# A change to a kernel

A Trainium2 kernel in Tile. Each change is traced through the code before it is run; then its result is given, and at the end why.

## The inputs

The reference program's inputs, by name, type and shape:

~~~text
x: float32 [64, 1024, 14, 14]
L0_conv_w1: float32 [256, 1024, 1, 1]
L0_conv_b1: float32 [256]
L0_conv_g1: float32 [256]
L0_conv_be1: float32 [256]
L0_conv_w2: float32 [256, 256, 3, 3]
L0_conv_b2: float32 [256]
L0_conv_g2: float32 [256]
L0_conv_be2: float32 [256]
L0_conv_w3: float32 [1024, 256, 1, 1]
L0_conv_b3: float32 [1024]
L0_conv_g3: float32 [1024]
L0_conv_be3: float32 [1024]
L0_conv_residual_scale: float32 [1]
L1_conv_w1: float32 [256, 1024, 1, 1]
L1_conv_b1: float32 [256]
L1_conv_g1: float32 [256]
L1_conv_be1: float32 [256]
L1_conv_w2: float32 [256, 256, 3, 3]
L1_conv_b2: float32 [256]
L1_conv_g2: float32 [256]
L1_conv_be2: float32 [256]
L1_conv_w3: float32 [1024, 256, 1, 1]
L1_conv_b3: float32 [1024]
L1_conv_g3: float32 [1024]
L1_conv_be3: float32 [1024]
L1_conv_residual_scale: float32 [1]
~~~

## The kernel

This version passes the check below. Parts that the changes do not touch are left out, as marked.

~~~python
import itertools
from contextlib import ExitStack
from functools import partial
import concourse.bass as bass
import concourse.tile as tile
from concourse import masks, mybir
from concourse._compat import with_exitstack
FP = mybir.dt.float32
AF = mybir.ActivationFunctionType
ALU = mybir.AluOpType
P = 128
N, C, H, W = 64, 1024, 14, 14
HW = H * W
M = 256
CS = C // P
MS = M // P
G = 2
T = N // G
PX = G * HW
WH = W // 2
EPS = 1e-5
NPX = N * HW
CH = 2
NZT = 6
FIRST, LAST = 12, 1
RUN = 3 * P
STEP = 4 * RUN
STEPS = (NPX - (FIRST + LAST) * CH * P) // STEP
LAG = 14
GI = 8
NG = N // GI
GPX = GI * HW
RT, NF = 4, 6
LINE = GI * W
BUFS = dict(ua=3, ub=3, t=2, r=4, sums=3, diffs=4, v=3, ls=3, f=2)
PARTS = 5
FOUR = 0, 2, 3, 4, 5
NKS = [4 if i in FOUR else 5 for i in range(NF)]
NK = max(NKS)
D1D2, D0, D3, D1, D2 = range(5)
SUM, DIFF, D0M2, D3M1 = range(4)
ODD, EVEN = range(2)
COLUMNS = "odd", "even"
B1, G1, BE1, B2, G2, BE2 = (MS * i for i in range(6))
B3, G3, BE3 = (6 * MS + CS * i for i in range(3))
RS = 6 * MS + 3 * CS
NPAR = RS + 1
@with_exitstack
def bottlenecks(ctx: ExitStack, tc: tile.TileContext, x, w1s, w2s, w3s, pars, out):
    nc = tc.nc
    keep = ctx.enter_context(tc.tile_pool(name="keep", bufs=1))
    small = ctx.enter_context(tc.tile_pool(name="small", bufs=2))
    dram = ctx.enter_context(tc.tile_pool(name="dram", bufs=1, space=bass.MemoryType.DRAM))
    y_all = keep.tile([P, MS, NPX], FP, tag="y", name="y")
    y_grp = y_all.rearrange("p s (g h l) -> p s g h l", g=NG, h=H)
    mids = [dram.tile([P, CS * PX], FP, tag=f"mid{t}", name=f"mid{t}") for t in range(T)]
    us = [
        [dram.tile([P, MS, MS, NKS[i], P], FP, tag=f"u{b}_{i}", name=f"u{b}_{i}") for i in range(NF)]
        for b in range(2)
    ]
    def two(t, s):
        j = t % (GI // G)
        return y_grp[:, s, t // (GI // G), :, j * G * W : (j + 1) * G * W]
    class Psum:
        def __init__(self, scope, cycle, **bufs):
            self.pool = scope.enter_context(tc.tile_pool(name="psum", bufs=1, space=bass.MemoryType.PSUM))
            self.cycle, self.bufs = itertools.cycle(cycle), bufs
        def tile(self, n=PX, tag=None):
            tag = tag or next(self.cycle)
            return self.pool.tile([P, 512], FP, tag=tag, name=tag, bufs=self.bufs.get(tag, 1))[:, :n]
    def load_x(pool, b, t, parts=1):
        xt = pool.tile([P, CS, PX], FP, tag="x", name=f"x_{b}_{t}")
        n = CS // parts
        for i in range(parts):
            nc.sync.dma_start(
                out=xt[:, i * n : (i + 1) * n, :].rearrange("p s f -> p (s f)"),
                in_=(x[t] if b == 0 else mids[t])[:, i * n * PX : (i + 1) * n * PX],
            )
        return xt
    def load_w1(pool, b, queue):
        w = pool.tile([P, MS, 2, CS // 2, P], FP, tag="w1", name=f"w1_{b}")
        for h in range(2):
            for o in range(MS):
                queue.dma_start(out=w[:, o, h], in_=w1s[b][:, o, h])
        return w
    def sums_tile(pool, n):
        return pool.tile([P, n, 4 * CS // 2 * P], FP, tag="ws", name="ws")
    def combine(a, s):
        s = s.rearrange("p (i s m) -> p i s m", i=4, m=P)
        s = [s[:, i] for i in range(4)]
        tc.keep_in_program_order(nc.vector.tensor_add(s[0], a[1][0], a[1][1]))
        nc.vector.tensor_sub(s[1], s[0], a[0][0])
        tc.keep_in_program_order(nc.vector.tensor_sub(s[2], a[0][0], a[1][0]))
        nc.vector.tensor_sub(s[3], a[0][1], s[1])
        return a, s
    def combine_w1(w, s):
        return combine([[w[:, o, h] for h in range(2)] for o in range(MS)], s)
    def combine_w3(w, s):
        n = CS // 2
        return combine([[w[:, k, o * n : (o + 1) * n] for k in range(MS)] for o in range(2)], s)
    def load_w3(pool, b):
        w = pool.tile([P, MS, CS, P], FP, tag="w3", name=f"w3_{b}")
        nc.sync.dma_start(out=w, in_=w3s[b])
        return w
    def matmul(*args, **kw):
        tc.keep_in_program_order(nc.tensor.matmul(*args, **kw))
    def filters(eng, b, s, o, spare, pinned=False):
        first, second = spare
        w, n = 3 * P, NK * P
        g = first[:, : 3 * w].rearrange("p (r m) -> p r m", r=3)
        even, quad = first[:, 3 * w : 4 * w], first[:, 4 * w : 5 * w]
        rest, twice = first[:, 5 * w + n :], second[:, 4 * n : 4 * n + w]
        nc.sync.dma_start(out=g, in_=w2s[b][:, s, o])
        yield
        def scaled(to, v, by):
            eng.tensor_scalar(to, v, by, None, ALU.mult)
        ins = eng.tensor_tensor(even, g[:, 0], g[:, 2], ALU.add)
        if pinned:
            tc.keep_in_program_order(ins)
        scaled(quad, g[:, 2], 4.0)
        eng.tensor_tensor(quad, quad, g[:, 0], ALU.add)
        scaled(twice, g[:, 1], 2.0)
        parts = {
            0: (g[:, 0], None, None, 1.0 / 4),
            1: (even, g[:, 1], ALU.add, -1.0 / 6),
            2: (even, g[:, 1], ALU.subtract, -1.0 / 6),
            3: (quad, twice, ALU.add, 1.0 / 24),
            4: (quad, twice, ALU.subtract, 1.0 / 24),
            5: (g[:, 2], None, None, 1.0),
        }
        for i, (row, more, op, by) in parts.items():
            u = second[:, (i - 1) * n :] if more is not None else first[:, 3 * w :][:, (2 * w if i == 0 else 0) :]
            u = u[:, : NKS[i] * P].rearrange("p (k m) -> p k m", k=NKS[i])
            if more is not None:
                v = rest[:, :w]
                eng.tensor_tensor(v, row, more, op)
                row = v
            if i in FOUR:
                r0, r1, r2 = (row[:, k * P : (k + 1) * P] for k in range(3))
                ends = rest[:, w : w + P]
                eng.tensor_tensor(ends, r0, r2, ALU.add)
                eng.tensor_tensor(u[:, SUM], ends, r1, ALU.add)
                eng.tensor_tensor(u[:, DIFF], ends, r1, ALU.subtract)
                scaled(u[:, SUM : DIFF + 1], u[:, SUM : DIFF + 1], 0.5 * by)
                scaled(u[:, D0M2], r0, -by)
                scaled(u[:, D3M1], r2, by)
            else:
                row = row.rearrange("p (k m) -> p k m", k=3)
                scaled(u[:, D0 : D3 + 1], row[:, 0::2], by)
                scaled(u[:, D1D2], row[:, 1], by)
                eng.tensor_tensor(
                    u[:, D1 : D2 + 1], u[:, D0 : D3 + 1], u[:, D1D2 : D1D2 + 1].to_broadcast([P, 2, P]), ALU.subtract
                )
            nc.gpsimd.dma_start(out=us[b][i][:, s, o], in_=u)
            yield
    class Seven:
        def bank(self, tag):
            return self.psum.tile(self.n, self.prefix + tag)
        def p1(self):
            self.y = self.bank("y")
            yield from self.product(self.y, self.a[0][0], self.b[0][0], True)
            self.after1()
        def p2(self):
            self.x = self.bank("x")
            yield from self.product(self.x, self.a[0][1], self.b[1][0], True)
            self.after2()
        def p3(self):
            yield from self.product(self.p, self.s[3], self.b[1][1], False)
            self.after3()
        def p4(self):
            yield from self.product(self.y, self.a[1][1], self.t4, False)
            self.after4()
        def p5(self):
            self.p = self.bank("p")
            yield from self.product(self.p, self.s[0], self.t1, True)
            self.after5()
        def p6(self):
            yield from self.product(self.y, self.s[1], self.t2, False)
            self.after6()
        def p7(self):
            yield from self.product(self.y, self.s[2], self.t3, False)
            self.after7()
        def last(self):
            yield from self.p3()
            yield from self.p4()
    def stream(items):
        before = None
        for now in items:
            yield from now.p1()
            if before is not None:
                yield from before.last()
            yield from now.p6()
            if before is not None:
                before.end()
            yield from now.p2()
            yield from now.p5()
            yield from now.p7()
            before = now
        yield from before.last()
        before.end()
    def act(*args, **kw):
        tc.keep_in_program_order(nc.scalar.activation(*args, **kw))
    class Conv1(Seven):
        prefix = "a"
        def __init__(self, psum, pool, xs, ts, w1, par, stats):
            self.psum, self.pool, self.ts, self.par, self.stats = psum, pool, ts, par, stats
            self.a, self.s = w1
            self.n = n = len(xs) * PX // 2
            px = [slice(0, n)] * 2 if len(xs) == 2 else [slice(0, n), slice(n, 2 * n)]
            self.b = [
                [xt[:, h * CS // 2 : (h + 1) * CS // 2, p] for xt, p in zip((xs[0], xs[-1]), px)] for h in range(2)
            ]
        def sum(self, i):
            return self.pool.tile([P, CS // 2, self.n], FP, tag=f"at{i}", name=f"at{i}")
        def product(self, bank, w, b, start):
            n = CS // 2
            for i in range(n):
                matmul(bank, w[:, i, :], b[:, i, :], start=start and i == 0, stop=i == n - 1, skip_group_check=True)
                yield
        def saved(self, tag):
            v = self.pool.tile([P, self.n], FP, tag=tag, name=tag)
            act(v, self.y, AF.Copy)
            return v
        def last(self):
            yield from self.p4()
            yield from self.p3()
        def end(self):
            if self.ts[-1] == T - 1 - len(self.ts):
                summarize(self.stats, T // 2 - 1, T - len(self.ts), PX)
        def result(self, o, i, bank, more=None):
            bias = self.par[:, B1 + o : B1 + o + 1]
            if len(self.ts) == 2:
                y = whole = two(self.ts[i], o)
            else:
                whole = two(self.ts[0], o)
                y = whole[:, i * H // 2 : (i + 1) * H // 2]
            ps, more = (v and v.rearrange("p (h l) -> p h l", l=G * W) for v in (bank, more))
            if more is None:
                act(y, ps, AF.Identity, bias=bias)
            else:
                nc.vector.scalar_tensor_tensor(y, ps, bias, more, ALU.add, ALU.add)
            if len(self.ts) == 2 or o != i:
                nc.vector.bn_stats(self.stats[:, o, self.ts[i % len(self.ts)], :], whole)
        def after1(self):
            self.u1 = self.saved("au1")
            self.t1, self.t2, self.t3 = (self.sum(i) for i in range(1, 4))
            nc.vector.tensor_sub(self.t3, self.b[1][1], self.b[0][1])
            nc.vector.tensor_add(self.t2, self.t3, self.b[0][0])
            nc.vector.tensor_sub(self.t1, self.b[0][1], self.b[0][0])
        def after2(self):
            self.result(0, 0, self.x, self.u1)
        def after3(self):
            self.result(0, 1, self.p, self.u2)
        def after4(self):
            self.result(1, 0, self.y)
        def after5(self):
            pass
        def after6(self):
            self.u2 = self.saved("au2")
            self.t4 = self.sum(4)
            nc.vector.tensor_sub(self.t4, self.b[1][0], self.t2)
        def after7(self):
            self.result(1, 1, self.p, self.saved("au3"))
    def column_sums(pool, ys, n):
        sums = []
        for i in range(4):
            v = pool.tile([P, n], FP, tag=f"ct{i}", name=f"ct{i}", bufs=2 if i > 1 else 1)
            sums.append(v.rearrange("p (h l) -> p h l", l=G * W))
        t1, t2, t3, t4 = sums
        nc.vector.tensor_sub(t3, ys[1][1], ys[0][1])
        nc.vector.tensor_add(t2, t3, ys[0][0])
        nc.vector.tensor_sub(t1, ys[0][1], ys[0][0])
        nc.vector.tensor_sub(t4, ys[1][0], t2)
        return sums
    class Conv3(Seven):
        prefix = "c"
        def __init__(self, psum, pool, xt, q, n, ys, sums, w3, aff, to):
            self.psum, self.pool, self.xt, self.n = psum, pool, xt, n
            self.o, self.to = (q, q + CS // 2), to
            (a, s), (self.scale, self.shift) = w3, aff
            self.a, self.s = [[w[:, q] for w in row] for row in a], [w[:, q] for w in s]
            self.b, (self.t1, self.t2, self.t3, self.t4) = ys, sums
            self.u12 = pool.tile([P, 2 * n], FP, tag="cu12", name="cu12", bufs=2)
        def product(self, bank, w, b, start):
            matmul(
                bank.rearrange("p (h l) -> p h l", l=G * W), w, b, start=start, stop=True, skip_group_check=True
            )
            yield
        def saved(self, v, row):
            o = self.o[row]
            act(v, self.y, AF.Identity, scale=self.scale[:, o : o + 1])
            return v
        def part(self, row, i):
            return self.xt[:, self.o[row], i * self.n : (i + 1) * self.n]
        def add(self, row, i, bank):
            o, v = self.o[row], self.part(row, i)
            nc.vector.scalar_tensor_tensor(v, bank, self.scale[:, o : o + 1], v, ALU.mult, ALU.add)
        def relu(self, row):
            o = self.o[row]
            v = self.xt[:, o, :]
            act(v, v, AF.Relu, bias=self.shift[:, o : o + 1])
        def after1(self):
            self.saved(self.u12[:, : self.n], 0)
        def after6(self):
            self.saved(self.u12[:, self.n :], 0)
        def after2(self):
            self.add(0, 0, self.x)
        def after5(self):
            self.add(1, 1, self.p)
        def after7(self):
            u3 = self.saved(self.pool.tile([P, self.n], FP, tag="cu3", name="cu3", bufs=2), 1)
            nc.gpsimd.tensor_add(self.part(1, 1), self.part(1, 1), u3)
        def after3(self):
            self.add(0, 1, self.p)
            v = self.xt[:, self.o[0], :]
            nc.gpsimd.tensor_add(v, v, self.u12)
        def after4(self):
            self.add(1, 0, self.y)
        def end(self):
            for row in range(2):
                self.relu(row)
            if self.to is not None:
                nc.scalar.dma_start(out=self.to, in_=self.xt.rearrange("p s f -> p (s f)"))
    class Conv3Pair(Conv3):
        def part(self, row, i):
            return self.xt[i][:, self.o[row], :]
        def after3(self):
            self.add(0, 1, self.p)
            for i in range(2):
                v = self.part(0, i)
                nc.gpsimd.tensor_add(v, v, self.u12[:, i * self.n : (i + 1) * self.n])
        def end(self):
            for i in range(2):
                o, v = self.o[0], self.part(0, i)
                act(v, v, AF.Relu, bias=self.shift[:, o : o + 1])
        def go_out(self):
            for i in range(2):
                o, v = self.o[1], self.part(1, i)
                tc.keep_in_program_order(
                    nc.vector.tensor_scalar(v, v, self.shift[:, o : o + 1], 0.0, ALU.add, ALU.max)
                )
            q, step = self.o[0], CS // 2
            for i in range(2):
                nc.sync.dma_start(
                    out=self.to[i].rearrange("p (s f) -> p s f", s=CS)[:, q::step, :], in_=self.xt[i][:, q::step, :]
                )
    def plain_conv1(psum, t, xt, a, par, stats):
        banks = [psum.tile() for o in range(MS)]
        for h in range(2):
            for o, ps in enumerate(banks):
                for s in range(CS // 2):
                    matmul(ps, a[o][h][:, s], xt[:, h * CS // 2 + s], start=h + s == 0, stop=h + s == CS // 2)
        for o, ps in enumerate(banks):
            y = two(t, o)
            nc.scalar.activation(
                y, ps.rearrange("p (h l) -> p h l", h=H), AF.Identity, bias=par[:, B1 + o : B1 + o + 1]
            )
            nc.vector.bn_stats(stats[:, o, t, :], y)
    def norm(s, y, aff, act=nc.scalar.activation):
        scale, shift = aff
        act(y, y, AF.Relu, bias=shift[:, s : s + 1], scale=scale[:, s : s + 1])
    def norm_vector(s, y, aff):
        scale, shift = aff
        nc.vector.tensor_scalar(y, y, scale[:, s : s + 1], shift[:, s : s + 1], ALU.mult, ALU.add)
        nc.vector.tensor_scalar(y, y, 0.0, None, ALU.max)
    def conv2(psum, pool, b, par, aff, stats):
        order = (1, 2), (3, 4), (NF - 1, 0)
        pairs = [(g, p) for g in range(NG) for p in order]
        each = list(itertools.product(range(MS), range(MS)))
        for tag in COLUMNS * 2:
            n = MS * RT * GI * WH
            matmul(psum.tile(n, tag), ident, ident[:, :1].to_broadcast([P, n]), start=True, stop=True)
        full = RT - 1
        moments = small.tile([P, MS, 2, NG - 2], FP, tag="moments", name="moments")
        center = small.tile([P, MS], FP, tag="center", name="center")
        first_stats = pool.tile([P, MS, PARTS, nc.vector.BN_STATS_DIM], FP, tag="first_stats", name="first_stats")
        idle = pool.tile([P, GPX], FP, tag="idle", name="idle")
        def rows(g, s, k, first, end):
            return y_grp[:, s, g, 4 * first + k - 1 : 4 * end + k - 4 : 4, :]
        def new(tag, tiles=RT):
            v = pool.tile([P, MS * RT * LINE], FP, tag=tag, name=tag, bufs=BUFS.get(tag, 1))
            return v[:, : MS * tiles * LINE].rearrange("p (s r l) -> p s r l", s=MS, r=tiles)
        def last(to, g, k, by, s=slice(0, MS)):
            nc.scalar.activation(to[:, s, RT - 1, :], y_grp[:, s, g, 4 * (RT - 1) + k - 1, :], AF.Copy, scale=by)
        def stt(to, a, by, c):
            nc.vector.scalar_tensor_tensor(to, a, by, c, ALU.mult, ALU.add)
        def combine(g, pair, between=None):
            ra, rb = (new("r", full if pair[0] == 3 else RT) for i in range(2))
            def ready(i, r):
                lines = (full if i in (3, 4) else RT) * GI
                r = r.rearrange("p s r (i w) -> p s (r i) w", i=GI)
                def half(tag):
                    return pool.tile([P, MS, RT * GI, WH], FP, tag=tag, name=tag, bufs=BUFS[tag])[:, :, :lines]
                sums, diffs = half("sums"), None
                nc.vector.tensor_add(sums, r[:, :, :, WH:], r[:, :, :, :WH])
                if i in FOUR:
                    diffs = half("diffs")
                    nc.gpsimd.tensor_sub(diffs, r[:, :, :, :WH], r[:, :, :, WH:])
                    v = pool.tile([P, MS * RT * GI * W], FP, tag="v", name="v", bufs=BUFS["v"])
# ... lines 400 to 409 left out
                for tag, a, e in (("ua", 0, 1), ("ub", 1, NKS[i])):
                    n = MS * MS * (NK - 1 if a else 1) * P
                    v = pool.tile([P, n], FP, tag=tag, name=tag, bufs=BUFS[tag])
# ... lines 413 to 457 left out
        class Products:
            def __init__(self, i, lines, r, sums, diffs, u, first):
                self.i, self.lines, self.n = i, lines, lines * WH
                self.r, self.sums, self.diffs, self.u, self.first = r, sums, diffs, u, first
                self.four = i in FOUR
            def bank(self, tag):
                return psum.tile(MS * self.n, tag).rearrange("p (o n) -> p o n", o=MS)
            def filter(self, s, o, k):
                return self.u[1][:, s, o, k - 1] if k else self.u[0][:, s, o, 0]
            def whole(self, tag, k, v):
                to = self.bank(tag)
                for o, s in each:
                    matmul(
                        to[:, o], self.filter(s, o, k), v[:, s].rearrange("p l c -> p (l c)"),
                        start=(s == 0), stop=(s == MS - 1),
                    )
                return to
            def biased(self, to, m):
                for v in to:
                    if self.i == 1:
                        for o in range(MS):
                            nc.scalar.activation(v[:, o], m[:, o], AF.Identity, bias=par[:, B2 + o : B2 + o + 1])
                    else:
                        nc.scalar.activation(v, m, AF.Copy)
            def later(self, k, v, op):
                l = self.whole("l", k, v)
                ls = pool.tile([P, MS * RT * GI * WH], FP, tag="ls", name="ls", bufs=BUFS["ls"])
                self.ls, self.op = ls[:, : MS * self.n].rearrange("p (o n) -> p o n", o=MS), op
                self.biased([self.ls], l)
            def start(self):
                self.ls = None
                self.banks = {q: self.bank(COLUMNS[q]) for q in (EVEN, ODD)}
                if not self.first:
                    self.biased(self.banks.values(), self.whole("m", 0, self.sums))
            def middle(self):
                if self.four:
                    self.later(DIFF, self.diffs, ALU.subtract)
# ... lines 495 to 516 left out
            def column(self, q, v=None):
                v = self.banks[q] if v is None else v
                return v.rearrange("p o (l c) -> p (o l) c", c=WH)
            def add(self, q, to, v):
                nc.vector.tensor_tensor(to, v, self.column(q, self.ls), ALU.add if q == EVEN else self.op)
        def half(f, q):
            return f.rearrange("p o r (i q c) -> p q (o r i) c", i=GI, q=2)[:, q]
        def outputs(c):
            f = new("f", c.lines // GI)
            for q in c.banks:
                c.add(q, half(f, q), c.column(q))
            return f
        def finish():
# ... lines 530 to 532 left out
                def stat(k, lines):
                    if to is not None:
                        for o in range(MS):
                            nc.vector.bn_stats(to[:, o, k, :], lines[:, o])
# ... lines 537 to 584 left out
            yield
        def entry(half, count, mean, var):
            to = stats[:, :, 0, 3 * half : 3 * half + 3]
            nc.vector.memset(to[:, :, 0], float(count))
            nc.vector.tensor_copy(to[:, :, 1], mean)
            nc.vector.tensor_scalar(to[:, :, 2], var, float(count), None, ALU.mult)
        def begin():
            mv = small.tile([P, MS, nc.vector.BN_AGGR_DIM], FP, tag="mv_first", name="mv_first")
            for o in range(MS):
                nc.vector.bn_aggr(mv[:, o, :], first_stats[:, o].rearrange("p t f -> p (t f)"))
            nc.vector.tensor_scalar(center, mv[:, :, 0], -1.0, None, ALU.mult)
            entry(0, GPX, mv[:, :, 0], mv[:, :, 1])
        def moment(g, o, k):
            act(
                idle, y_all[:, o, g * GPX : (g + 1) * GPX], (AF.Identity, AF.Square)[k], bias=center[:, o : o + 1],
                accum_out=moments[:, o, k, g - 1 : g],
            )
        def merge():
            n = GPX * (NG - 2)
            m = small.tile([P, MS, 2], FP, tag="m12", name="m12")
            for o in range(MS):
                nc.vector.tensor_reduce(m[:, o], moments[:, o], mybir.AxisListType.X, ALU.add)
            nc.vector.tensor_scalar(m, m, 1.0 / n, None, ALU.mult)
            var = small.tile([P, MS], FP, tag="m12var", name="m12var")
            nc.vector.tensor_mul(var, m[:, :, 0], m[:, :, 0])
            nc.vector.tensor_sub(var, m[:, :, 1], var)
            nc.vector.tensor_sub(m[:, :, 0], m[:, :, 0], center)
            entry(1, n, m[:, :, 0], var)
        top = 8
        norm(0, y_grp[:, 0, 0], aff)
        norm_vector(1, y_grp[:, 1, 0, :top], aff)
        def items():
            for g, pair in pairs:
                first = (g, pair) == pairs[0]
                for item in combine(g, pair, partial(norm, 1, y_grp[:, 1, 0, top:], aff) if first else None):
                    yield item
        def long_work(g, k):
            if g + 1 < NG and k in (1, 2):
                norm(k - 1, y_grp[:, k - 1, g + 1], aff, act)
                return
            i = (0, None, None, 1, 2, 3)[k] if g + 1 < NG else k
            if g > 1 and i < 4:
                moment(g - 1, i // 2, i % 2)
# ... lines 628 to 647 left out
    def conv3(psum, t, o, w3):
        ps = psum.tile()
        for s in range(MS):
            matmul(
                ps.rearrange("p (h l) -> p h l", h=H), w3[:, s, o, :], two(t, s), start=(s == 0), stop=(s == MS - 1)
            )
        return ps
    def gram(psum, pool, homes, aff, less, beside):
        g0, g1 = psum.tile(M + 1, "cp"), psum.tile(P + 1, "ap")
        zts = [pool.tile([P, CH, M + 1], FP, tag=f"zt{i}", name=f"zt{i}") for i in range(NZT)]
# ... lines 658 to 667 left out
        def spread(k):
            x = homes[k % 2][:, : MS * STEP].rearrange("p (s j f) -> p s j f", s=MS, j=4)
            for i, j in itertools.product(range(4), range(4)):
                queue = nc.gpsimd if (4 * i + j) % 8 in (2, 5, 7) else nc.sync
                a = start + k * STEP + i * RUN
                queue.dma_start(out=x[32 * i : 32 * i + 32, :, j], in_=y_all[32 * j : 32 * j + 32, :, a : a + RUN])
            return x.rearrange("p s j f -> p (s j) f")
        def by_tensor(a):
            tp = psum.tile(CH * M)
# ... lines 677 to 687 left out
        def by_vector(x, i):
            zt = next(zts)
            tc.keep_in_program_order(
                nc.vector.transpose(
                    zt[:, :, :M].rearrange("p b (n c) -> p b n c", c=32),
                    x[:, :, i * CH * 32 : (i + 1) * CH * 32].rearrange("p n (b r) -> p b n r", r=32),
                )
            )
            return zt
        def pairs():
            for i in range(FIRST):
                yield by_tensor(i * CH * P)
            for k in range(STEPS):
                x = ready.pop(0)
                for i in range(RUN // (CH * 32)):
                    yield by_vector(x, i)
                if k + 2 < STEPS:
                    ready.append(spread(k + 2))
            for i in range(LAST):
                yield by_tensor(NPX - (LAST - i) * CH * P)
        ready = [spread(k) for k in range(2)]
        total = NPX // (CH * P)
        before = None
        for k, zt in enumerate(itertools.chain(pairs(), (None,))):
            if before is not None:
                for c in range(CH):
                    first, last = k == 1 and c == 0, k == total and c == CH - 1
                    matmul(g0, before[:, c, 0:P], before[:, c, :], start=first, stop=last)
                    matmul(g1, before[:, c, P:M], before[:, c, P:], start=first, stop=last)
            before = zt
            if k in beside:
                beside[k]()
        return g0, g1
    def conv3_stats(psum, one, grams, w3, mv):
        g0p, g1p = grams
        g0 = one.tile([P, M + 1], FP, tag="g0", name="g0")
        g1 = one.tile([P, P + 1], FP, tag="g1", name="g1")
        off = one.tile([P, P], FP, tag="goff", name="goff")
        nc.vector.tensor_scalar(g0, g0p, 1.0 / NPX, None, ALU.mult)
        nc.scalar.activation(g1, g1p, AF.Copy, scale=1.0 / NPX)
        nc.vector.tensor_scalar(off, g0[:, P:M], 2.0, None, ALU.mult)
        means = g0[:, M:], g1[:, P:]
        quad = psum.tile(2 * CS, "ax").rearrange("p (o k) -> p o k", k=2)
        ones = one.tile([P, 1], FP, tag="ones", name="ones")
        nc.vector.memset(ones, 1.0)
        half = CS // 2
        q = one.tile([P, MS, C], FP, tag="q", name="q")
        for h in range(2):
            cols = slice(h * half, (h + 1) * half)
            t0, t1 = psum.tile(half * P), psum.tile(half * P)
            matmul(t0, g0[:, 0:P], w3[:, 0, cols, :], start=True, stop=True)
            matmul(t1, off, w3[:, 0, cols, :], start=True, stop=False)
            matmul(t1, g1[:, 0:P], w3[:, 1, cols, :], start=False, stop=True)
            qs = [q[:, s, h * half * P : (h + 1) * half * P] for s in range(MS)]
            for s, t in ((0, t0), (1, t1)):
                nc.vector.tensor_mul(qs[s], t, w3[:, s, cols, :].rearrange("p o c -> p (o c)"))
            nc.vector.tensor_add(qs[0], qs[0], qs[1])
        for o in range(CS):
            for s in range(MS):
                matmul(quad[:, o, 0:1], w3[:, s, o, :], means[s], start=(s == 0), stop=(s == MS - 1))
        for o in range(CS):
            matmul(quad[:, o, 1:2], q[:, 0, o * P : (o + 1) * P], ones, start=True, stop=True)
        nc.vector.tensor_copy(mv, quad)
        sq = small.tile([P, CS], FP, tag="sq", name="sq")
        nc.vector.tensor_mul(sq, mv[:, :, 0], mv[:, :, 0])
        nc.vector.tensor_sub(mv[:, :, 1], mv[:, :, 1], sq)
    def residual(psum, xt, b, t, w3, aff, made=()):
        scale, shift = aff
        to = mids[t] if b == 0 else out[t]
        step = 2 if b == 1 and t == T - 1 else CS
        for o in range(CS):
            ps = made[o] if o < len(made) else conv3(psum, t, o, w3)
            v = xt[:, o, :]
            nc.vector.scalar_tensor_tensor(v, ps, scale[:, o : o + 1], v, ALU.mult, ALU.add)
            nc.scalar.activation(v, v, AF.Relu, bias=shift[:, o : o + 1])
            if (o + 1) % step == 0:
                queue = nc.gpsimd if step == CS else nc.sync
                queue.dma_start(
                    out=to[:, (o + 1 - step) * PX : (o + 1) * PX],
                    in_=xt[:, o + 1 - step : o + 1, :].rearrange("p s f -> p (s f)"),
                )
    def final(psum, pool, xpool, xs, a, w3, aff):
        units = []
        def pairs():
            for t in range(1, T - 1, 2):
                ys = [[two(t + i, s) for i in range(2)] for s in range(MS)]
                sums = column_sums(pool, ys, PX)
                for q in range(CS // 2):
                    units.append(Conv3Pair(psum, pool, xs[t : t + 2], q, PX, ys, sums, w3, aff, out[t : t + 2]))
                    yield units[-1]
                    while len(units) > 2:
                        units.pop(0).go_out()
                    if q == 1:
                        for i in range(len(xs), min(t + 5, T)):
                            xs.append(load_x(xpool, 1, i))
        for _ in stream(pairs()):
            pass
        for unit in units:
            unit.go_out()
        residual(psum, xs[T - 1], 1, T - 1, a, aff)
    def fused(psum, pool, xpool, xs, w1, w3, aff, par, stats):
        def last_convs():
            for t in range(1, T):
                if t + 1 < T:
                    xs.append(load_x(xpool, 0, t + 1))
                ys = [[two(t, s)[:, i * H // 2 : (i + 1) * H // 2] for i in range(2)] for s in range(MS)]
                n = PX // 2
                sums = column_sums(pool, ys, n)
                for q in range(CS // 2):
                    yield Conv3(psum, pool, xs[t], q, n, ys, sums, w3, aff, mids[t] if q == CS // 2 - 1 else None)
        def first_convs():
            for t in range(T):
                yield Conv1(psum, pool, xs[t : t + 1], (t,), w1, par, stats)
        a, c = stream(first_convs()), stream(last_convs())
        for i in range(LAG):
            next(c)
        while True:
            more = next(a, "end"), next(c, "end")
            if more == ("end", "end"):
                break
    def stats_tile(n, name):
        return keep.tile([P, n, T, nc.vector.BN_STATS_DIM], FP, tag=f"stats{n}", name=name)
    def summarize(stats, half, end, count):
        n = stats.shape[1]
        mv = small.tile([P, n, 2, nc.vector.BN_AGGR_DIM], FP, tag=f"part{n}", name="part")
        bounds = 0, half, end
# ... lines 814 to 818 left out
        for h in range(2):
            to, c = stats[:, :, end - 1, 3 * h : 3 * h + 3], float(count * (bounds[h + 1] - bounds[h]))
            nc.vector.memset(to[:, :, 0:1], c)
            nc.vector.tensor_copy(to[:, :, 1:2], mv[:, :, h, 0:1])
            nc.vector.tensor_scalar(to[:, :, 2:3], mv[:, :, h, 1:2], c, None, ALU.mult)
    def aggregate(stats, first):
        n = stats.shape[1]
        mv = small.tile([P, n, nc.vector.BN_AGGR_DIM], FP, tag=f"mv{n}", name="mv")
        for o in range(n):
            nc.vector.bn_aggr(mv[:, o, :], stats[:, o, first:, :].rearrange("p t f -> p (t f)"))
        return mv
    def affine(mv, n, par, g, be, conv_bias=None):
        def tl(name):
            return small.tile([P, n], FP, tag=f"{name}{n}", name=name)
        v, sd, r, q = tl("v"), tl("sd"), tl("r"), tl("q")
        nc.scalar.activation(sd, mv[:, :, 1], AF.Sqrt, bias=eps)
        nc.vector.tensor_scalar(v, mv[:, :, 1], EPS, None, ALU.add)
        nc.vector.reciprocal(r, sd)
        nc.vector.tensor_mul(q, r, v)
        nc.vector.scalar_tensor_tensor(q, q, -0.5, r, ALU.mult, ALU.mult)
        nc.vector.scalar_tensor_tensor(r, q, 1.5, r, ALU.add, ALU.mult)
        scale, shift = tl("scale"), tl("shift")
        nc.vector.tensor_mul(scale, r, par[:, g : g + n])
        if conv_bias is None:
            off = mv[:, :, 0]
        else:
            off = tl("off")
            bias = par[:, conv_bias : conv_bias + n]
            nc.vector.tensor_add(off, mv[:, :, 0], bias)
            nc.vector.tensor_sub(off, off, bias)
        nc.vector.scalar_tensor_tensor(shift, off, -1.0, scale, ALU.mult, ALU.mult)
        nc.vector.tensor_add(shift, shift, par[:, be : be + n])
        return scale, shift
    def softplus(par):
        a = par[:, RS : RS + 1]
        def tl(name):
            return small.tile([P, 1], FP, tag=name, name=name)
        u, w, l, d, z = tl("u"), tl("w"), tl("l"), tl("d"), tl("z")
        nc.vector.tensor_scalar(u, a, -1.0, None, ALU.mult)
        nc.vector.tensor_tensor(u, u, a, ALU.min)
        nc.scalar.activation(u, u, AF.Exp)
        nc.vector.tensor_scalar(w, u, 1.0, None, ALU.add)
        nc.scalar.activation(l, w, AF.Ln)
        nc.vector.tensor_scalar(d, w, 1.0, None, ALU.subtract)
        nc.vector.tensor_scalar(z, d, 0.0, None, ALU.is_equal)
        nc.vector.tensor_add(d, d, z)
# ... lines 865 to 872 left out
    ident = keep.tile([P, P], FP, tag="ident", name="ident")
    eps = keep.tile([P, 1], FP, tag="eps", name="eps")
# ... lines 875 to 877 left out
    with tc.tile_pool(name="first", bufs=1) as one, tc.tile_pool(
        name="first_x", bufs=4
    ) as xpool, ExitStack() as scope:
        psum = Psum(scope, ["ps"], ps=4, ay=2)
        w1 = load_w1(one, 0, nc.scalar)
        pair = [load_x(xpool, 0, t, 4 if t == 0 else 2) for t in range(2)]
        for b in range(2):
            p = keep.tile([P, NPAR], FP, tag=f"par{b}", name=f"par{b}")
            nc.scalar.dma_start(out=p, in_=pars[b][:, :NPAR])
            par.append(p)
        masks.make_identity(nc, ident)
        w1 = combine_w1(w1, sums_tile(one, 1)[:, 0])
        for t, xt in enumerate(pair):
            plain_conv1(psum, t, xt, w1[0], par[0], stats1)
        spare = [y_all[:, i, NPX - CS * PX :] for i in range(MS)]
        pieces = [(0, 0, 0), (0, 0, 1), (0, 1, 0), (0, 1, 1), (1, 0, 0), (1, 0, 1)]
        work = itertools.chain.from_iterable(filters(nc.vector, *piece, spare) for piece in pieces)
        total, free = (1 + NF) * len(pieces), T // 2 - 1 - CS // MS
        def items():
            for i, t in enumerate(range(2, T, 2)):
                xs = [load_x(xpool, 0, t + i) for i in range(2)]
                yield Conv1(psum, one, xs, (t, t + 1), w1, par[0], stats1)
                if i < free:
                    for _ in itertools.islice(work, total * (i + 1) // free - total * i // free):
                        pass
        for _ in stream(items()):
            pass
    for b in range(2):
        pb = par[b]
        sp = softplus(pb)
        minus_c = keep.tile([P, MS], FP, tag="minus_c", name="minus_c")
        nc.vector.tensor_scalar(minus_c, pb[:, BE2 : BE2 + MS], 0.0, -1.0, ALU.max, ALU.mult)
        aff = affine(aggregate(stats1, T - 3 + b), MS, pb, G1, BE1)
        stats2 = keep.tile([P, MS, 1 + PARTS, nc.vector.BN_STATS_DIM], FP, tag="stats2", name=f"stats2_{b}")
        with tc.tile_pool(name=f"conv2_{b}", bufs=1) as pool, ExitStack() as scope:
            conv2(Psum(scope, ["l"], l=2, m=2, odd=2, even=2), pool, b, pb, aff, stats2)
        with tc.tile_pool(name=f"last_{b}", bufs=1) as one, tc.tile_pool(
            name=f"last_x_{b}", bufs=4 if b == 0 else 5
        ) as xpool:
            w3 = load_w3(one, b)
            if b == 0:
                w1 = load_w1(one, b + 1, nc.sync)
            aff = affine(aggregate(stats2, 0), MS, pb, G2, BE2)
            with ExitStack() as scope:
                if b == 0:
                    psum = Psum(scope, ["cy", "ay", "cx", "cy", "ay"], cy=2, ay=2)
                else:
                    psum = Psum(scope, ["cy", "cx"], cy=2, cx=2, cp=2)
                with tc.tile_pool(name=f"gram_{b}", bufs=1) as pool:
                    def less(k, y):
                        if b == 0 and y.shape[-1] == GPX:
                            nc.scalar.activation(y, y, AF.Identity, bias=minus_c[:, k : k + 1])
                        else:
                            nc.vector.tensor_scalar(y, y, minus_c[:, k : k + 1], None, ALU.add)
                    def x_tile(name):
                        return xpool.tile([P, CS * PX], FP, tag="x", name=name)
                    ws = sums_tile(one, 2 - b)
                    homes = [x_tile("home") if b else ws.rearrange("p i n -> p (i n)"), x_tile("home")]
                    weights = []
                    def combined():
                        if b == 0:
                            weights.append(combine_w1(w1, ws[:, 1]))
                        weights.append(combine_w3(w3, ws[:, 0]))
                    beside = {FIRST + STEPS * RUN // (CH * 32): combined}
                    if b == 0:
                        second = x_tile("spare")
                        work = [filters(nc.vector, 1, 1, o, (x_tile("spare"), second), pinned=True) for o in range(MS)]
                        for piece in work:
                            next(piece)
                        work = itertools.chain.from_iterable(work)
                        beside.update({1 + 3 * i: partial(next, work) for i in range(MS * NF)})
                    grams = gram(psum, pool, homes, aff, less, beside)
                    made = [conv3(psum, 0, o, w3) for o in range(2)]
                    mv3 = small.tile([P, CS, nc.vector.BN_AGGR_DIM], FP, tag="mv3", name="mv3")
                    conv3_stats(psum, pool, grams, w3, mv3)
                aff = affine(mv3, CS, pb, G3, BE3, conv_bias=B3)
                for a in aff:
                    nc.vector.tensor_scalar(a, a, sp, None, ALU.mult)
                xs = [load_x(xpool, b, t) for t in range(2 if b == 0 else 5)]
                residual(psum, xs[0], b, 0, w3, aff, made)
                with tc.tile_pool(name=f"rest_{b}", bufs=1) as pool:
                    if b == 1:
                        final(psum, pool, xpool, xs, w3, *weights, aff)
                        return
                    stats1 = stats_tile(MS, f"stats1_{b + 1}")
                    fused(psum, pool, xpool, xs, *weights, aff, par[b + 1], stats1)
def kernel(**inputs):
# ... lines 965 to 967 left out
    def packed(b):
        def get(name):
            return np.asarray(inputs[f"L{b}_conv_{name}"])
        cols = [get(n).reshape(P, MS) for n in ("b1", "g1", "be1", "b2", "g2", "be2")]
        cols += [get(n).reshape(P, CS) for n in ("b3", "g3", "be3")]
        cols.append(np.broadcast_to(get("residual_scale").reshape(1, 1), (P, 1)))
        w1 = get("w1").reshape(P, MS, P, CS).transpose(2, 3, 1, 0)
        w1 = w1.reshape(P, 2, CS // 2, MS, P).transpose(0, 3, 1, 2, 4)
        w2 = get("w2").reshape(P, MS, P, MS, 3, 3).transpose(2, 3, 4, 5, 1, 0)
        w2 = w2.transpose(0, 1, 4, 2, 3, 5).reshape(P, MS, MS, 3, 3 * P)
        w3 = get("w3").reshape(P, CS, P, MS).transpose(2, 3, 1, 0)
        return {f"w1_{b}": w1, f"w2_{b}": w2, f"w3_{b}": w3, f"par_{b}": np.concatenate(cols, axis=1)}
    x = np.asarray(inputs["x"]).reshape(T, G, P, CS, H, WH, 2)[..., ::-1].transpose(0, 2, 3, 4, 1, 6, 5)
    arrays = {"x": x.reshape(T, P, CS * PX), **packed(0), **packed(1)}
    arrays = {f"in_{k}": np.ascontiguousarray(v) for k, v in arrays.items()}
    nc = bacc.Bacc("TRN2", target_bir_lowering=False, num_devices=1)
    aps = {
        k: nc.dram_tensor(k, v.shape, mybir.dt.from_np(v.dtype), kind="ExternalInput").ap()
        for k, v in arrays.items()
    }
    out = nc.dram_tensor("out", (T, P, CS * PX), FP, kind="ExternalOutput").ap()
# ... lines 989 to 996 left out
~~~

## The check

Each version is built for the chip and then run in the instruction-level simulator with its race detector on. The run must end, and the outputs must be finite and agree with the reference within bounds. A version can fail by a data race, a semaphore race, a deadlock, NaN or inf, wrong values, a read of memory that it has not written, or a refusal by the build. The simulator fills memory that was never written with NaN and refuses most reads of bytes that still belong to an earlier tile. Tile gives a tile its slot at its first write; tiles of one tag take their slots in the order in which the code first writes them, while other ready work may be reordered; a deadlock over slots is found when the kernel is built.

## Change 1, to the kernel above

~~~diff
--- before.py
+++ after.py
@@ -22,7 +22,7 @@
 NPX = N * HW
 CH = 2
 NZT = 6
-FIRST, LAST = 12, 1
+FIRST, LAST = 18, 1
 RUN = 3 * P
 STEP = 4 * RUN
 STEPS = (NPX - (FIRST + LAST) * CH * P) // STEP
@@ -37,6 +37,7 @@
 FOUR = 0, 2, 3, 4, 5
 NKS = [4 if i in FOUR else 5 for i in range(NF)]
 NK = max(NKS)
+FSTEPS = 11
 D1D2, D0, D3, D1, D2 = range(5)
 SUM, DIFF, D0M2, D3M1 = range(4)
 ODD, EVEN = range(2)
@@ -104,54 +105,73 @@
         return w
     def matmul(*args, **kw):
         tc.keep_in_program_order(nc.tensor.matmul(*args, **kw))
-    def filters(eng, b, s, o, spare, pinned=False):
+    def filters(pieces, spare):
         first, second = spare
-        w, n = 3 * P, NK * P
-        g = first[:, : 3 * w].rearrange("p (r m) -> p r m", r=3)
-        even, quad = first[:, 3 * w : 4 * w], first[:, 4 * w : 5 * w]
-        rest, twice = first[:, 5 * w + n :], second[:, 4 * n : 4 * n + w]
-        nc.sync.dma_start(out=g, in_=w2s[b][:, s, o])
-        yield
-        def scaled(to, v, by):
-            eng.tensor_scalar(to, v, by, None, ALU.mult)
-        ins = eng.tensor_tensor(even, g[:, 0], g[:, 2], ALU.add)
-        if pinned:
+        n, w = 4 * P, 3 * P
+        def view(v, a, k):
+            return v[:, a * P : (a + k) * P].rearrange("p (k m) -> p k m", m=P)
+        rows = first[:, : 3 * n].rearrange("p (r k m) -> p r k m", r=3, m=P)
+        c2, c4, c3 = (view(first, 12 + 4 * i, 4) for i in range(3))
+        c1 = view(second, 18, 5)
+        loads = []
+        def load(piece):
+            b, s, o = piece
+            g = second[:, len(loads) % 2 * 3 * w :][:, : 3 * w]
+            nc.sync.dma_start(out=g.rearrange("p (r m) -> p r m", r=3), in_=w2s[b][:, s, o])
+            loads.append(g.rearrange("p (r k m) -> p r k m", r=3, m=P))
+        def run(ins):
             tc.keep_in_program_order(ins)
-        scaled(quad, g[:, 2], 4.0)
-        eng.tensor_tensor(quad, quad, g[:, 0], ALU.add)
-        scaled(twice, g[:, 1], 2.0)
-        parts = {
-            0: (g[:, 0], None, None, 1.0 / 4),
-            1: (even, g[:, 1], ALU.add, -1.0 / 6),
-            2: (even, g[:, 1], ALU.subtract, -1.0 / 6),
-            3: (quad, twice, ALU.add, 1.0 / 24),
-            4: (quad, twice, ALU.subtract, 1.0 / 24),
-            5: (g[:, 2], None, None, 1.0),
-        }
-        for i, (row, more, op, by) in parts.items():
-            u = second[:, (i - 1) * n :] if more is not None else first[:, 3 * w :][:, (2 * w if i == 0 else 0) :]
-            u = u[:, : NKS[i] * P].rearrange("p (k m) -> p k m", k=NKS[i])
-            if more is not None:
-                v = rest[:, :w]
-                eng.tensor_tensor(v, row, more, op)
-                row = v
-            if i in FOUR:
-                r0, r1, r2 = (row[:, k * P : (k + 1) * P] for k in range(3))
-                ends = rest[:, w : w + P]
-                eng.tensor_tensor(ends, r0, r2, ALU.add)
-                eng.tensor_tensor(u[:, SUM], ends, r1, ALU.add)
-                eng.tensor_tensor(u[:, DIFF], ends, r1, ALU.subtract)
-                scaled(u[:, SUM : DIFF + 1], u[:, SUM : DIFF + 1], 0.5 * by)
-                scaled(u[:, D0M2], r0, -by)
-                scaled(u[:, D3M1], r2, by)
-            else:
-                row = row.rearrange("p (k m) -> p k m", k=3)
-                scaled(u[:, D0 : D3 + 1], row[:, 0::2], by)
-                scaled(u[:, D1D2], row[:, 1], by)
-                eng.tensor_tensor(
-                    u[:, D1 : D2 + 1], u[:, D0 : D3 + 1], u[:, D1D2 : D1D2 + 1].to_broadcast([P, 2, P]), ALU.subtract
-                )
-            nc.gpsimd.dma_start(out=us[b][i][:, s, o], in_=u)
+        def sums(to, a, b, op):
+            run(nc.vector.tensor_tensor(to, a, b, op))
+        def sums_with(to, a, by, b):
+            run(nc.vector.scalar_tensor_tensor(to, a, by, b, ALU.mult, ALU.add))
+        load(pieces[0])
+        for piece, following in itertools.zip_longest(pieces, pieces[1:]):
+            b, s, o = piece
+            g = loads[-1]
+            def scaled(v, by):
+                act(v, v, AF.Copy, scale=by)
+            def out(i, u, a=0):
+                nc.gpsimd.dma_start(out=us[b][i][:, s, o, a : a + u.shape[1]], in_=u)
+            act(rows[:, :, D0M2], g[:, :, 0], AF.Copy, scale=-2.0)
+            act(rows[:, :, D3M1], g[:, :, 2], AF.Copy, scale=2.0)
+            sums(rows[:, :, SUM], g[:, :, 0], g[:, :, 2], ALU.add)
+            yield
+            sums(rows[:, :, DIFF], rows[:, :, SUM], g[:, :, 1], ALU.subtract)
+            yield
+            sums(rows[:, :, SUM], rows[:, :, SUM], g[:, :, 1], ALU.add)
+            if following is not None:
+                load(following)
+            yield
+            r0, r1, r2 = (rows[:, i] for i in range(3))
+            sums(c2, r0, r2, ALU.add)
+            yield
+            sums_with(c4, r2, 4.0, r0)
+            scaled(r0, 1.0 / 8)
+            out(0, r0)
+            yield
+            sums(c2, c2, r1, ALU.subtract)
+            scaled(r2, 1.0 / 2)
+            out(5, r2)
+            yield
+            sums_with(c3, r1, 2.0, c4)
+            scaled(c2, -1.0 / 12)
+            out(2, c2)
+            yield
+            sums_with(c4, r1, -2.0, c4)
+            scaled(c3, 1.0 / 48)
+            out(3, c3)
+            yield
+            sums(g[:, 0], g[:, 0], g[:, 2], ALU.add)
+            scaled(c4, 1.0 / 48)
+            out(4, c4)
+            yield
+            sums(c1[:, :3], g[:, 0], g[:, 1], ALU.add)
+            yield
+            sums(c1[:, 3:], c1[:, 0:3:2], c1[:, 1:2].to_broadcast([P, 2, P]), ALU.subtract)
+            scaled(c1, -1.0 / 6)
+            for to, a, e in ((D0, 0, 1), (D1D2, 1, 2), (D3, 2, 5)):
+                out(1, c1[:, a:e], to)
             yield
     class Seven:
         def bank(self, tag):
@@ -183,18 +203,24 @@
         def last(self):
             yield from self.p3()
             yield from self.p4()
-    def stream(items):
+    def stream(items, beside=lambda: None):
         before = None
         for now in items:
             yield from now.p1()
             if before is not None:
+                beside()
                 yield from before.last()
+                beside()
             yield from now.p6()
             if before is not None:
                 before.end()
+            beside()
             yield from now.p2()
+            beside()
             yield from now.p5()
+            beside()
             yield from now.p7()
+            beside()
             before = now
         yield from before.last()
         before.end()
@@ -890,17 +916,18 @@
         for t, xt in enumerate(pair):
             plain_conv1(psum, t, xt, w1[0], par[0], stats1)
         spare = [y_all[:, i, NPX - CS * PX :] for i in range(MS)]
-        pieces = [(0, 0, 0), (0, 0, 1), (0, 1, 0), (0, 1, 1), (1, 0, 0), (1, 0, 1)]
-        work = itertools.chain.from_iterable(filters(nc.vector, *piece, spare) for piece in pieces)
-        total, free = (1 + NF) * len(pieces), T // 2 - 1 - CS // MS
+        pieces = list(itertools.product(range(2), range(MS), range(MS)))
+        work = filters(pieces, spare)
+        total, calls, count = FSTEPS * len(pieces), 6 * (T // 2 - 1 - CS // MS), itertools.count(1)
+        def beside():
+            i = next(count)
+            for _ in itertools.islice(work, total * i // calls - total * (i - 1) // calls):
+                pass
         def items():
-            for i, t in enumerate(range(2, T, 2)):
+            for t in range(2, T, 2):
                 xs = [load_x(xpool, 0, t + i) for i in range(2)]
                 yield Conv1(psum, one, xs, (t, t + 1), w1, par[0], stats1)
-                if i < free:
-                    for _ in itertools.islice(work, total * (i + 1) // free - total * i // free):
-                        pass
-        for _ in stream(items()):
+        for _ in stream(items(), beside):
             pass
     for b in range(2):
         pb = par[b]
@@ -925,10 +952,7 @@
                     psum = Psum(scope, ["cy", "cx"], cy=2, cx=2, cp=2)
                 with tc.tile_pool(name=f"gram_{b}", bufs=1) as pool:
                     def less(k, y):
-                        if b == 0 and y.shape[-1] == GPX:
-                            nc.scalar.activation(y, y, AF.Identity, bias=minus_c[:, k : k + 1])
-                        else:
-                            nc.vector.tensor_scalar(y, y, minus_c[:, k : k + 1], None, ALU.add)
+                        nc.vector.tensor_scalar(y, y, minus_c[:, k : k + 1], None, ALU.add)
                     def x_tile(name):
                         return xpool.tile([P, CS * PX], FP, tag="x", name=name)
                     ws = sums_tile(one, 2 - b)
@@ -939,13 +963,6 @@
                             weights.append(combine_w1(w1, ws[:, 1]))
                         weights.append(combine_w3(w3, ws[:, 0]))
                     beside = {FIRST + STEPS * RUN // (CH * 32): combined}
-                    if b == 0:
-                        second = x_tile("spare")
-                        work = [filters(nc.vector, 1, 1, o, (x_tile("spare"), second), pinned=True) for o in range(MS)]
-                        for piece in work:
-                            next(piece)
-                        work = itertools.chain.from_iterable(work)
-                        beside.update({1 + 3 * i: partial(next, work) for i in range(MS * NF)})
                     grams = gram(psum, pool, homes, aff, less, beside)
                     made = [conv3(psum, 0, o, w3) for o in range(2)]
                     mv3 = small.tile([P, CS, nc.vector.BN_AGGR_DIM], FP, tag="mv3", name="mv3")
~~~

### Trace

1. Hunks, in order.
- `FIRST` goes from 12 to 18, which changes `STEPS`, `start`, the by_tensor/by_vector split and the PSUM tag cycle.
- `FSTEPS = 11` is new.
- `filters` is rewritten as one generator over all pieces. It touches `y_all` tails, `w2s`, `us`, ScalarE, VectorE and both DMA queues.
- `stream` gains `beside` calls.
- The first block uses 8 pieces and new pacing.
- `less` runs only on VectorE.
- The gram stage for b=0 loses its `spare` tiles and filter work.

2. Sizes after `FIRST = 18`. NPX is 12544. (18+1)*256 = 4864, leaving 7680, and STEP is 1536, so STEPS = 5 exactly. Pairs are 18 + 5*6 + 1 = 49 = NPX/256. The last `by_tensor` starts at 12288. `by_tensor` covers 0 to 4608, and the by_vector part begins there if `start` is FIRST*CH*P, but that line is left out. `combined` sits at 18 + 30 = 48, as 12 + 36 was.

3. At k=48, is a home still being read when `combine_w3` writes `ws[:, 0]`? Pair 48 is the last by_tensor; the by_vector calls are 18 to 47 and already traced. Home 0 overlaps `ws`, so the write is traced after all its readers and Tile adds the wait. `spread` runs for k = 0..4, on homes 0,1,0,1,0, and from k = 2 on each after the six transposes that used that home. MS*STEP = 3072 fits in 3136.

4. PSUM tags move with the number of by_tensor calls. Could `made` now hold a bank that `conv3_stats` needs? For b=0 the five-tag cycle stands at 19 if each call takes one tile. `made` gets index 4 `ay` and index 0 `cy`. The four stats tiles get `ay`, `cx`, `cy`, `ay`. One `ay` and one `cy` are held, each tag has 2 buffers, and the second stats `ay` follows the release of the first by `tensor_mul`. For b=1 the cycle has two tags and 19 has the parity of 13, so `made` takes one `cx` and one `cy`, each with another buffer free. Bank sums stay cy2+ay2+cx+cp+ap+ax = 8 and cy2+cx2+cp2+ap+ax = 8. No slot cycle arises.

5. Layout of the filter scratch. Each `spare` row is 3136 long. In `first`: rows 0..1536, c2 1536..2048, c4 2048..2560, c3 2560..3072. In `second`: g at 0..1152 and 1152..2304, c1 2304..2944. All are disjoint and in bounds. `load` uses len(loads)%2 before the append, so pieces alternate. Loading piece 1 after the third step of piece 0 writes the other half; at piece 1, loading piece 2 overwrites piece 0's g, whose last readers (the c1 sums) are traced earlier.

6. Arithmetic for the four-column parts. Old parts hold 0.5*by*(r0+r2±r1), -by*r0 and by*r2. New `rows` hold twice that without `by`: SUM = g0+g2, then DIFF = SUM-g1, then SUM += g1, D0M2 = -2 g0, D3M1 = 2 g2. Final factors must be by/2: 1/8 for i=0, 1/2 for i=5, -1/12 for i=2, 1/48 for 3 and 4. All match. Is r0 scaled before its last unscaled use? c2 = r0+r2 and c4 = 4 r2 + r0 are both traced before `scaled(r0, 1.0 / 8)`; r2 is scaled after both. r1 is never scaled. c3 = 2 r1 + c4 comes before c4 becomes c4 - 2 r1. Parts 3 and 4 are right.

7. Part 1. `g[:, 0]` becomes row0+row2, c1[:, :3] adds row1, giving columns 0, 1, 2. c1[:, 3:] = (col0-col1, col2-col1). D1D2, D0, D3, D1, D2 are 0 to 4. The output loop sends c1[0] to 1, c1[1] to 0 and c1[2:5] to 2..5. That equals the old u, with factor -1/6. The five slots of `us[b][1]` are all filled once. The others write four slots with NKS 4. In c1[:, 3:] output and inputs are disjoint.

8. Is every byte written before its read? g comes by DMA; `rows` has all four slots written by two acts and the SUM and DIFF sums before `r0, r1, r2` are read. c2, c4, c3 and c1 are each written first. The pieces are the full product, so us[1] with s=1, formerly made in gram, now has a writer here.

9. Pacing is the sharp place: `spare` starts at pixel 9408 = 6*1568, so it is the home of t = 24..31. If filter steps are traced after a Conv1 result for t=24, they destroy y. Yields per piece: 11, matching FSTEPS; total = 88. calls = 6*(16-1-4) = 66. The first item makes 4 calls, since two are under `before is not None`. Later items make 6. Before item 11 (t=24): 4 + 60 = 64 calls. Item 11 makes call 65 after p1 and 66 after `before.last()`.

10. What does item 11 write before call 66? `after1` writes au1 and at1..at3, not y. `before.last()` writes t=22,23, which is group 5, pixels below 9408. The first y write of t=24 is `self.result(0, 0, self.x, self.u1)` in after2, after call 67. At i=66, total*i//calls = 88, so the 88th yield, after the last `out`, is reached. Call 67 requests one more and merely ends the generator. Middle check: i=33 gives 44-42 = 2 steps. The lead is two products, p6 and p2, but it holds deterministically in Python order.

11. Can y of t=24 land before the last filter DMAs have read c1? c1 lies in the pixels of t = 28..31 and shares no bytes with that write; where a write of y overlaps what a GpSimd-queue DMA reads, Tile makes it wait for that DMA's completion. The same covers r0 being rewritten by the next piece while `out(0, r0)` is in flight, and `scaled` on ScalarE against the VectorE sums.

12. Could pinning produce a deadlock? Filter sums are pinned on VectorE and acts on ScalarE, in trace order. Each dependency points backwards in that order: a g load waits for earlier sums and acts, and a DMA out for its act. The filters allocate no tiles, so they add no slot wait; `load_x` keeps its two-items-in-four-slots pattern.

13. Operand rules. All operands are SBUF fp32 with at most three dims for VectorE and ScalarE, starting at partition 0, so no quadrant mismatch arises. `AF.Copy` with an immediate scale computes func(scale*in), as the Trainium skill's ScalarE page states. DMAs carry fp32 to fp32 without a cast.

14. Names. `act` is defined after `filters` but before it is called. The local `out` hides the kernel's `out` only inside `filters`. `beside` is rebound to a dict later, after the first stream has been drained. `count`, `total` and `calls` are not rebound during the stream. Other `stream` callers get the lambda.

15. `less` on VectorE does the same add of `minus_c`, which is [P,1] fp32; its callers inside gram are left out. With the spares gone, b=0 takes one `x` slot of four in the gram stage. Removing filter work from `beside` leaves only key 48, and `if k in beside` handles that.

16. Weighing. No fault follows from the printed lines. The riskiest access is the filter scratch in the tail of `y_all`, closed by the count in steps 9 and 10: call 66 ends before p2 of t=24. Residual doubt lies with the unseen gram lines that may depend on `FIRST`. The forecast is a pass.

Verdict before the run: it passes the check (chance of passing: 88 in 100).

### Result

The version passed the check.

## Why change 1 passed

A near version deadlocked:

~~~text
DeadlockException: Deadlock detected!
Tile cx_4181 (needed by I-4183, InstMatmult from kernel.py::107) is waiting for a slot of tag 'cx' (without tag= or offset=, a tile's tag is its name) of pool 'psum' (bufs=1); all of that tag's slots are held by cx_4155.
Tile x_0_4_4558 (needed by I-4559, InstDMACopy from kernel.py::76) is waiting for a slot of tag 'x' of pool 'last_x_0' (bufs=4); all of that tag's slots are held by x_0_0_4237, x_0_1_4239, x_0_2_4280, x_0_3_4404.
If the tiles on a line above must be live at the same time, raise bufs= for their tag or give some of them another tag.
  line 1006, in kernel: with tile.TileContext(nc) as tc:
~~~

From that version to this one:

~~~diff
--- before.py
+++ after.py
@@ -23,5 +23,5 @@
 CH = 2
 NZT = 6
-FIRST, LAST = 7, 0
+FIRST, LAST = 18, 1
 RUN = 3 * P
 STEP = 4 * RUN
~~~

The place most easily broken is the PSUM tag cycle for b=0, `["cy", "ay", "cx", "cy", "ay"]`. Each `by_tensor` advances it, so `FIRST + LAST` modulo 5 decides which tags `made` holds through `conv3_stats`. `made` is released only in `residual`, which needs the statistics. `cx` has one buffer, `cy` and `ay` two.

With 18 + 1 = 19 calls, `made` takes `ay`, `cy`. The products in `conv3_stats` take `ay`, `cx`, `cy`, `ay`, and the second `ay` can reuse the first's slot after `nc.vector.tensor_mul(qs[s], t, ...)`. With 13, `made` took `cy`, `ay` and the products `cy`, `ay`, `cx`, `cy`, which also fits.

With 7 + 0 = 7, `made` takes `cx`, `cy` and the products `ay`, `cy`, `ay`, `cx`. The fourth likely is `cx_4181`, waiting on `cx_4155`, likely `made[0]`. That closes the cycle, and `x_0_4_4558` waits downstream because the slots of `x` are freed only after `residual` and the work after it. Only `FIRST, LAST` differs. The rule comes from the code and the message: a tile kept across later allocations of its tag, and released only after work that needs those later tiles, needs a spare buffer, or some of the tiles need another tag. Tile found this while building, so nothing reached a chip.

The trace in hindsight. Step 4 decided it: it walked the cycle from 19, named both held tags and the four later ones, and found a free slot for each. Recounted, its numbers hold, as do 88 yields, 66 calls, and call 66 ending before the first write for t=24 in steps 9 and 10. Step 4 rests on one default-tag tile per `by_tensor`: `tp = psum.tile(CH * M)` is printed, the rest of that body is not, and the near version's message agrees with that count. Step 2 took `start` from a left-out line, as it said, and step 15 left `less`'s callers open. The pass settles both doubts for the simulator. The near version's failure concerns only the cycle, so the filter pacing rests on the count and the pass.

To carry over. When a change alters how many tiles are drawn from a cycled list of PSUM tags, recompute the tags of the tiles held across the next stage and check that each later draw of those tags still has a buffer that can be freed.
